# Decoder layer: windowed self-attention, cross-attention and quantised gated feed-forward

A Trainium2 kernel in raw Bass, and a series of changes to it. Each change is traced through the code, then its result is given.

The attention block runs one `body` per iteration from -2 to 34, with its stages LOAD, PREP, SELF, MID, CROSS and END working on batches i + 2 down to i - 3. Each iteration has eight slots, and in each slot `pe` issues score, transpose and weighted-value matmuls plus the projection and transpose jobs that `JOBS` names. For most jobs `act` writes a high part from PSUM and raises `s_hi`, and `dve` finishes the job and raises `s_got`; before a job `pe` waits on the `s_got` of the job that `job_before` finds in the same list of `BANK_JOBS`. `sp` runs the loads, stores and SBUF-to-SBUF copies into `q_dup`, `k_both`, `k2_both`, `v` and `q2_dup` in its own program order, and counting semaphores join the engines. Later blocks compute the gated feed-forward network from scratch tensors in DRAM.

## The inputs

The reference program's inputs, by name, type and shape:

~~~text
x: float32 [32, 256, 256]
ctx_1024: float32 [32, 120, 256]
mask_1x1xSxS2_fk1: float32 [1, 1, 256, 120]
L0_attn_Wq: float32 [256, 256]
L0_attn_bq: float32 [256]
L0_attn_Wk: float32 [256, 256]
L0_attn_bk: float32 [256]
L0_attn_Wv: float32 [256, 256]
L0_attn_bv: float32 [256]
L0_attn_Wo: float32 [256, 256]
L0_attn_bo: float32 [256]
L0_xattn_Wq: float32 [256, 256]
L0_xattn_bq: float32 [256]
L0_xattn_Wk: float32 [256, 256]
L0_xattn_bk: float32 [256]
L0_xattn_Wv: float32 [256, 256]
L0_xattn_bv: float32 [256]
L0_xattn_Wo: float32 [256, 256]
L0_xattn_bo: float32 [256]
L0_ffn_w_gate: float32 [768, 256]
L0_ffn_w_up: float32 [768, 256]
L0_ffn_w_down: float32 [256, 768]
~~~

## The kernel

This version passes the check below. Parts that the changes do not touch are left out, as marked.

~~~python
from contextlib import ExitStack
import concourse.bass as bass
from concourse import mybir
F32 = mybir.dt.float32
F16 = mybir.dt.float16
BF16 = mybir.dt.bfloat16
ALU = mybir.AluOpType
ACT = mybir.ActivationFunctionType
AX = mybir.AxisListType
RMAX = bass.bass_isa.ReduceOp.max
P = 128
BATCH, SEQ, D = 32, 256, 256
HEADS = 16
HD = D // HEADS
NC = D // P
NT = SEQ // P
HU = 4
GROUPS = HEADS // HU
HALF = HU * HD
UNITS = NT * HEADS // HU
WIN = 64
NWIN = SEQ // WIN
CTX = 120
FF = 768
NM = FF // P
QBLOCK = 32
TOK = BATCH * SEQ
GRP = 512
NG = TOK // GRP
EPS = 1e-5
XN = 256.0
WS = 256.0
QK = 8.0
VS = 64.0
LOGIT = 1.0 / (QK * QK * HD ** 0.5)
SHIFT = 10.0
NEG = -1e30
MASK_SCALE = -1e9
MAGIC = 1.5 * 2.0 ** 23
QMAX = 32767.0
TINY = 1e-12
SIG = 65536.0
LOAD, PREP, SELF, MID, CROSS, END = 2, 1, 0, -1, -2, -3
JOBS = [["P1", "X1"], ["P2"], ["P3", "X2"], ["B1", "D1"], ["B2"], ["D2"], ["P4", "B3"], ["B4", "D3"]]
ORDER = [j for slot in JOBS for j in slot]
STAGE = {"P": PREP, "B": MID, "X": MID, "D": END}
FIRST_IT, LAST_IT = -LOAD, BATCH - 1 - END
LOOP_FROM, LOOP_TO = 4, BATCH - LOAD
class Iteration:
    def __init__(self, pair, parity):
        self.pair, self.parity = pair, parity
        self.i, self.fixed = pair * 2 + parity, isinstance(pair, int)
    def has(self, off):
        return not self.fixed or 0 <= self.i + off < BATCH
    def batch(self, off):
        return self.i + off
    def par(self, off):
        return (self.parity + off) % 2
    def nth(self, off):
        return self.pair + (self.parity + off) // 2
def pipeline(eng, body):
    for i in range(FIRST_IT, LOOP_FROM):
        body(Iteration(i // 2, i % 2))
    with eng.Fori(LOOP_FROM // 2, LOOP_TO // 2, 1) as pair:
        body(Iteration(pair, 0))
        body(Iteration(pair, 1))
    for i in range(LOOP_TO, LAST_IT + 1):
        body(Iteration(i // 2, i % 2))
def lag(stage, k, d):
    return (stage, k - d) if k >= d else (stage - 1, k - d + UNITS)
BANK_JOBS = [["P1", "P2", "X2", "D1", "D2", "B3", "D3"], ["X1", "P3", "B1", "B2", "P4", "B4"]]
def job_before(it, job):
    jobs = BANK_JOBS[0] if job in BANK_JOBS[0] else BANK_JOBS[1]
    n = jobs.index(job)
    for back in range(1, 8 * len(jobs)):
        name = jobs[(n - back) % len(jobs)]
        stage = STAGE[name[0]] + (n - back) // len(jobs)
        if it.has(stage):
            return name, stage
    return None
def decoder_kernel(nc, x, ctx_in, mask, w_self, b_self, w_cross, b_cross, w_gate, w_up, w_down, out):
    x_d = x.rearrange("b (t p) d -> b p t d", p=P)
    out_g = out.rearrange("b (t p) d -> (b t) p d", p=P)
    x1_d = nc.dram_tensor("x1_scratch", [BATCH, P, NT, D], F32, kind="Internal").ap()
    x2_d = nc.dram_tensor("x2_scratch", [BATCH, P, NT, D], F32, kind="Internal").ap()
    h_d = nc.dram_tensor("h_scratch", [BATCH, P, NC, SEQ], F32, kind="Internal").ap()
    raw_d = nc.dram_tensor("raw_scratch", [2, NG, NM, P, GRP], F32, kind="Internal").ap()
    o_d = nc.dram_tensor("o_scratch", [NG, NM, P, GRP], F32, kind="Internal").ap()
    top = ExitStack()
    with top:
        def sb(name, shape, dt=F32, ctx=top):
            return ctx.enter_context(nc.sbuf_tensor(name, shape, dt))
        def sem(name):
            return top.enter_context(nc.semaphore(name))
        banks = [top.enter_context(nc.psum_tensor(f"bank{n}", [P, 512], F32)) for n in range(8)]
# ... lines 96 to 99 left out
        S_H, I_H, S_U, C_U, S_G, C_G, S_P, C_P, S_O, C_O, RED, ALL, REAL = range(13)
        def st(n):
            return stats[:, n:n + 1]
# ... lines 103 to 107 left out
        SQ, SK, SV, SO, CQ, CK, CV, CO = range(8)
# ... lines 109 to 126 left out
        with ExitStack() as c0:
# ... lines 128 to 149 left out
            LOADED = 16 * (8 + 16 + 3 + 1)
            @block.gpsimd
            def _(pool):
# ... lines 153 to 175 left out
                step(pool.tensor_copy(mask_b[:, 1, :], mask_b[:, 0, :]))
                pool.memset(mask_b[0:64, 0, 0:WIN], NEG).then_inc(s_const, 1)
                step(pool.memset(k_blk[:, :, :, :, 0:WIN].rearrange("p a g h n -> p (a g h) n"), 0.0))
            @block.vector
# ... lines 180 to 299 left out
        A = Attention("self", SELF, P, 0, 2, 4)
        C = Attention("cross", CROSS, CTX, 1, 3, 5)
# ... lines 302 to 336 left out
        BLK, DUP, VCOPY = HU, 16 * 4, 16 * 2
        def unit(b, k):
            return b * UNITS + (k + 1)
        with nc.Block() as block:
            @block.sync
            def _(sp):
                def duplicate(dst, src, par, done):
                    for half_of_chunk in range(2):
                        rows = slice(HALF * half_of_chunk, HALF * (half_of_chunk + 1))
                        for side in range(2):
                            sp.dma_start(dst[HALF * side:HALF * (side + 1), par, half_of_chunk::2, :],
                                         src[rows, :, :]).then_inc(done, 16)
                def both_parts(dst, src, done):
                    for half_of_chunk in range(2):
                        rows = slice(HALF * half_of_chunk, HALF * (half_of_chunk + 1))
                        for part in range(2):
                            side = half_of_chunk if part == 0 else 1 - half_of_chunk
                            sp.dma_start(dst[HALF * side:HALF * (side + 1), half_of_chunk::2, :],
                                         src[rows, :, part, :]).then_inc(done, 16)
                def body(it):
                    if it.has(LOAD):
                        b = it.batch(LOAD)
                        if it.has(LOAD - 2):
                            sp.wait_ge(LN1.s_done, it.batch(LOAD - 2) + 1)
                        sp.dma_start(x_in[:, it.par(LOAD), :, :], x_d[b]).then_inc(s_x[it.par(LOAD)], 16)
                    if it.has(SELF):
                        b = it.batch(SELF)
                        if it.has(SELF - 1):
                            sp.wait_ge(s_job["X1"], it.batch(SELF - 1) + 1)
                        sp.dma_start(ctx_sb[:, :], ctx_in[b]).then_inc(s_ctx, 16)
                    if it.has(MID):
                        b = it.batch(MID)
                        if it.has(MID - 1):
                            sp.wait_ge(s_got["B2"], it.batch(MID - 1) + 1)
                        sp.dma_start(x_mid[:, :, :], x_d[b]).then_inc(s_xm, 16)
                    if it.has(END):
                        b = it.batch(END)
                        sp.wait_ge(s_x1w, 16 * (b + 1))
                        sp.dma_start(x1_back[:, :, :], x1_d[b]).then_inc(s_x1b, 16)
                    if it.has(PREP):
                        b, par = it.batch(PREP), it.par(PREP)
                        if it.has(PREP - 2):
                            sp.wait_ge(A.s_scores, unit(b - 2, UNITS - 1))
                        sp.wait_ge(s_hi["P2"], b + 1)
                        duplicate(q_dup, q_hi, par, s_qdup)
                    if it.has(MID):
                        b = it.batch(MID)
                        if it.has(MID - 1):
                            sp.wait_ge(s_k2blk, BLK * b)
                        sp.wait_ge(s_got["X2"], b + 1)
                        both_parts(k2_both, k2_t, s_k2both)
                    if it.has(PREP):
                        b = it.batch(PREP)
                        if it.has(PREP - 1):
                            sp.wait_ge(s_kblk, BLK * b)
                        sp.wait_ge(s_got["P3"], b + 1)
                        both_parts(k_both, k_t, s_kboth)
                    if it.has(MID):
                        b, par = it.batch(MID), it.par(MID)
                        sp.wait_ge(s_got["B2"], b + 1)
                        sp.dma_start(x1_d[b], x1[:, :, :]).then_inc(s_x1w, 16)
                    if it.has(END):
                        b = it.batch(END)
                        sp.wait_ge(s_got["D2"], b + 1)
                        sp.dma_start(x2_d[b], x2[:, :, :]).then_inc(s_x2w, 16)
                    if it.has(PREP):
                        b, par = it.batch(PREP), it.par(PREP)
                        sp.wait_ge(s_got["P4"], b + 1)
                        sp.dma_start(v[0:WIN, par, 1, 1, :, :], v[WIN:P, par, 0, 0, :, :]).then_inc(s_vwin, 16)
                        sp.dma_start(v[WIN:P, par, 1, :, :, :], v[0:WIN, par, 0, :, :, :]).then_inc(s_vwin, 16)
                    if it.has(MID):
                        b, par = it.batch(MID), it.par(MID)
                        sp.wait_ge(s_hi["B4"], b + 1)
                        duplicate(q2_dup, q2_hi, par, s_q2dup)
                    if it.has(END):
                        b = it.batch(END)
                        sp.wait_ge(s_hi["D3"], b + 1)
                        sp.dma_start(h_d[b], h_t[:, :, :]).then_inc(s_hw, 16)
                pipeline(sp, body)
                sp.wait_ge(s_x1w, 16 * BATCH)
                sp.wait_ge(s_x2w, 16 * BATCH)
                sp.wait_ge(s_hw, 16 * BATCH)
            @block.tensor
            def _(pe):
                def product(dst, lhs, rhs, first=True, last=True):
                    pe.matmul(dst, lhs[0], rhs[0], start=first, stop=False)
                    pe.matmul(dst, lhs[1], rhs[0], start=False, stop=False)
                    return pe.matmul(dst, lhs[0], rhs[1], start=False, stop=last)
                def parts(t):
                    return t(0), t(1)
# ... lines 427 to 440 left out
                def scores_self(it, k):
                    b, par = it.batch(SELF), it.par(SELF)
                    t, g = divmod(k, GROUPS)
                    if k == 0:
                        pe.wait_ge(s_got["P2"], b + 1)
                        pe.wait_ge(s_qdup, DUP * (b + 1))
                        pe.wait_ge(s_kblk, BLK * (b + 1))
                    if k or it.has(SELF - 1):
                        pe.wait_ge(A.s_u, unit(b, k - 1))
                    pe.matmul(A.s_bank[:, :], ident_b[:, :],
                              mask_b[:, t, :].unsqueeze(1).to_broadcast([P, HU, P]), start=True, stop=False)
                    for j in range(2):
                        w = 2 * t + j
                        tok = slice(t * P + WIN * j, t * P + WIN * (j + 1))
                        last = logits(A.s_bank[WIN * j:WIN * (j + 1), :], q_dup[:, par, g, tok],
                                      q_lo[:, par, :, tok], k_blk[:, par, :, :, WIN * w:WIN * w + P], g, False)
                    last.then_inc(A.s_scores, 1)
                def scores_cross(it, k):
                    b, par = it.batch(CROSS), it.par(CROSS)
                    t, g = divmod(k, GROUPS)
                    if k == 0:
                        pe.wait_ge(s_got["B4"], b + 1)
                        pe.wait_ge(s_q2dup, DUP * (b + 1))
                        pe.wait_ge(s_k2blk, BLK * (b + 1))
                    if k or it.has(CROSS - 1):
                        pe.wait_ge(C.s_y, unit(b, k - 1))
                    tok = slice(t * P, (t + 1) * P)
                    logits(C.s_bank[:, 0:HU * CTX], q2_dup[:, par, g, tok], q2_lo[:, par, :, tok],
                           k2_blk[:, par, :, :, :], g, True).then_inc(C.s_scores, 1)
                def transposes(att_, it, k):
                    off, kk = lag(att_.stage, k, 1)
                    if not it.has(off):
                        return
                    b = it.batch(off)
                    pe.wait_ge(att_.s_u, unit(b, kk))
                    if kk or it.has(off - 1):
                        pe.wait_ge(att_.s_hi, unit(b, kk - 1))
                        pe.wait_ge(att_.s_p32, unit(b, kk - 1))
                    n = att_.keys
                    for q in range(HU):
                        last = pe.transpose(att_.t_bank[0:n, q * P:(q + 1) * P],
                                            att_.u[:, kk % 2, q * n:(q + 1) * n], ident[:, :])
                    last.then_inc(att_.s_t, 1)
                def weighted_values(att_, it, k):
                    off, kk = lag(att_.stage, k, 3)
                    if not it.has(off):
                        return
                    b, par = it.batch(off), it.par(off)
                    t, g = divmod(kk, GROUPS)
                    if att_ is A and kk == 0:
                        pe.wait_ge(s_vwin, VCOPY * (b + 1))
                    pe.wait_ge(att_.s_hi, unit(b, kk))
                    pe.wait_ge(att_.s_lo, unit(b, kk))
                    if g == 0 and (t or it.has(off - 1)):
                        pe.wait_ge(att_.s_o, b * NT + t)
                    for q in range(HU):
                        hd = HU * g + q
                        for j in range(2 if att_ is A else 1):
                            rows = slice(WIN * j, WIN * (j + 1)) if att_ is A else slice(0, P)
                            cols = slice(q * P + rows.start, q * P + rows.stop)
                            if att_ is A:
                                vw = v[:, par, 1 - j, t, hd, :]
                                vh, vl = vw[:, 0:HD + 1], vw[:, HD + 1:]
                            else:
                                vh, vl = v2_hi[:, par, hd, :], v2_lo[:, par, hd, :]
                            hi = att_.p_hi[0:att_.keys, kk % 4, cols]
                            lo = att_.p_lo[0:att_.keys, kk % 4, cols]
                            dst = att_.o_bank[rows, hd * (HD + 1):(hd + 1) * (HD + 1)]
                            pe.matmul(dst, hi, vh, start=True, stop=False)
                            pe.matmul(dst[:, 0:HD], hi, vl, start=False, stop=False)
                            last = pe.matmul(dst, lo, vh, start=False, stop=True)
                    last.then_inc(att_.s_pv, 1)
# ... lines 513 to 518 left out
                def job(it, name):
# ... lines 520 to 525 left out
                    if before:
                        pe.wait_ge(s_got[before[0]], it.batch(before[1]) + 1)
                    if name == "P1":
                        pe.wait_ge(LN1.s_done, b + 1)
                        last = transpose_tiles(bank, xn)
                    elif name in ("P2", "P3"):
                        if name == "P2":
                            pe.wait_ge(s_got["P1"], b + 1)
                        for m in range(NC):
                            last = project(bank[:, m * SEQ:(m + 1) * SEQ], SQ if name == "P2" else SK, True,
# ... lines 536 to 546 left out
                    elif name in ("B2", "D2"):
                        att_ = A if name == "B2" else C
                        pe.wait_ge(s_got[name[0] + "1"], b + 1)
                        for t in range(NT):
                            last = project(bank[:, t * D:(t + 1) * D], SO if name == "B2" else CO, False,
# ... lines 552 to 556 left out
                    elif name == "B4":
                        pe.wait_ge(s_got["B3"], b + 1)
                        for m in range(NC):
                            last = project(bank[:, m * SEQ:(m + 1) * SEQ], CQ, True,
                                           lambda c, hl: xn2_t[:, c, hl, :],
                                           slice(m * P, (m + 1) * P), ones16[:, 0, :])
                    elif name == "X1":
                        pe.wait_ge(s_ctx, 16 * (b + 1))
                        for c in range(NC):
                            last = pe.transpose(bank[:, c * CTX:(c + 1) * CTX], ctx_sb[:, c * P:(c + 1) * P],
                                                ident[0:CTX, 0:CTX])
                    elif name == "X2":
                        pe.wait_ge(s_got["X1"], b + 1)
                        for m in range(NC):
                            project(bank[:, m * CTX:(m + 1) * CTX], CK, True, lambda c, hl: ctx_t[:, c, hl, :],
                                    slice(m * P, (m + 1) * P), ones16[:, 1, 0:CTX])
                        last = project(bank[0:CTX, NC * CTX:NC * CTX + D], CV, False,
                                       lambda c, hl: ctx_t[:, c, hl, :], slice(0, D), ones16[:, 1, 0:CTX])
                    elif name == "D3":
                        pe.wait_ge(LN3.s_done, b + 1)
                        last = transpose_tiles(bank, h)
                    last.then_inc(s_job[name], 1)
                def body(it):
                    for k in range(UNITS):
                        if it.has(SELF):
                            scores_self(it, k)
                        if it.has(CROSS):
                            scores_cross(it, k)
                        for name in JOBS[k]:
                            job(it, name)
                        for att_ in (A, C):
                            transposes(att_, it, k)
                            weighted_values(att_, it, k)
                pe.wait_ge(s_init, 1)
                pipeline(pe, body)
            @block.scalar
            def _(act):
                def exps(att_, it, k):
                    off, kk = lag(att_.stage, k, 1)
                    if not it.has(off):
                        return
                    b, n = it.batch(off), att_.keys
                    act.wait_ge(att_.s_t, unit(b, kk))
                    if kk >= 4 or it.has(off - 1):
                        act.wait_ge(att_.s_pv, unit(b, kk - 4))
                    if kk >= 2 or it.has(off - 1):
                        act.wait_ge(att_.s_lo, unit(b, kk - 2))
                    act.activation(att_.p_hi[0:n, kk % 4, :], att_.t_bank[0:n, :], ACT.Exp).then_inc(att_.s_hi, 1)
                    act.activation(att_.p32[0:n, kk % 2, :], att_.t_bank[0:n, :], ACT.Exp).then_inc(att_.s_p32, 1)
                def cols(bank, n):
                    return bank[:, 0:NC * n].rearrange("p (c t) -> p c t", c=NC)
                def job(it, name):
                    off = STAGE[name[0]]
                    if not it.has(off) or name in ("B2", "D2"):
                        return
                    b, par, bank = it.batch(off), it.par(off), job_bank[name]
                    act.wait_ge(s_job[name], b + 1)
                    if name == "P1":
                        if it.has(off - 1):
                            act.wait_ge(s_job["P4"], b)
                        last = act.activation(xn_t[:, :, 0, :], cols(bank, SEQ), ACT.Copy)
                    elif name == "P2":
                        if it.has(off - 1):
                            act.wait_ge(s_qdup, DUP * b)
                            act.wait_ge(s_got["P2"], b)
                        last = act.activation(q_hi[:, :, :], cols(bank, SEQ), ACT.Copy, scale=QK / (XN * WS))
                    elif name == "P3":
                        if it.has(off - 1):
                            act.wait_ge(s_kboth, DUP * b)
                        last = act.activation(k_t[:, :, 0, :], cols(bank, SEQ), ACT.Copy, scale=QK / (XN * WS))
                    elif name == "P4":
                        if it.has(off - 2):
                            act.wait_ge(A.s_pv, unit(b - 2, UNITS - 1))
                        last = act.activation(v[:, par, 0, :, :, 0:HD],
                                              bank[:, :].rearrange("p (w h d) -> p w h d", w=2, h=HEADS),
                                              ACT.Copy, scale=VS / (XN * WS))
                    elif name in ("B1", "D1"):
                        att_ = A if name == "B1" else C
                        if it.has(off - 1):
                            act.wait_ge(s_job[name[0] + "2"], b)
                        last = act.activation(att_.o_t[:, :, 0, :], cols(bank, SEQ), ACT.Copy)
                    elif name == "B3":
                        if it.has(off - 1):
                            act.wait_ge(s_job["B4"], b)
                        last = act.activation(xn2_t[:, :, 0, :], cols(bank, SEQ), ACT.Copy)
                    elif name == "B4":
                        if it.has(off - 1):
                            act.wait_ge(s_q2dup, DUP * b)
                            act.wait_ge(s_got["B4"], b)
                        last = act.activation(q2_hi[:, :, :], cols(bank, SEQ), ACT.Copy, scale=QK / (XN * WS))
                    elif name == "X1":
                        if it.has(off - 1):
                            act.wait_ge(s_job["X2"], b)
                        last = act.activation(ctx_t[:, :, 0, :], cols(bank, CTX), ACT.Copy, scale=VS)
                    elif name == "X2":
                        if it.has(off - 1):
                            act.wait_ge(s_k2both, DUP * b)
                        if it.has(off - 2):
                            act.wait_ge(C.s_pv, unit(b - 2, UNITS - 1))
                        act.activation(k2_t[:, :, 0, :], cols(bank, CTX), ACT.Copy,
                                       scale=QK / (VS * WS)).then_inc(s_hi["X2"], 1)
                        last = act.activation(v2_hi[:, par, :, 0:HD],
                                              bank[0:CTX, NC * CTX:NC * CTX + D].rearrange("p (h d) -> p h d", h=HEADS),
                                              ACT.Copy, scale=VS / (VS * WS))
                    elif name == "D3":
                        if it.has(off - 1):
                            act.wait_ge(s_hw, 16 * b)
                        last = act.activation(h_t[:, :, :], cols(bank, SEQ), ACT.Copy)
                    last.then_inc(s_hi[name], 1)
                def block_diagonal(it, j):
                    if it.has(PREP):
                        b, par = it.batch(PREP), it.par(PREP)
                        if j == 0:
                            act.wait_ge(s_kboth, DUP * (b + 1))
                            if it.has(PREP - 2):
                                act.wait_ge(A.s_scores, unit(b - 2, UNITS - 1))
                        act.activation(k_blk[:, par, :, j, WIN:WIN + SEQ], k_both[:, :, :], ACT.Copy,
                                       scale=head_rows[:, j:j + 1]).then_inc(s_kblk, 1)
                    if it.has(MID):
                        b, par = it.batch(MID), it.par(MID)
                        if j == 0:
                            act.wait_ge(s_k2both, DUP * (b + 1))
                            if it.has(MID - 2):
                                act.wait_ge(C.s_scores, unit(b - 2, UNITS - 1))
                        act.activation(k2_blk[:, par, :, j, :], k2_both[:, :, :], ACT.Copy,
                                       scale=head_rows[:, j:j + 1]).then_inc(s_k2blk, 1)
                def body(it):
                    for k in range(UNITS):
                        for name in JOBS[k]:
                            job(it, name)
                        exps(A, it, k)
                        exps(C, it, k)
                        if k >= UNITS - HU:
                            block_diagonal(it, k - (UNITS - HU))
                act.wait_ge(s_init, 1)
                pipeline(act, body)
            @block.vector
            def _(dve):
                def wide(v, n):
                    return v.unsqueeze(2).to_broadcast([P, HU, n])
                def shifts(it, k):
                    r, t = k % 2, k // (UNITS // NT)
                    both = it.has(SELF), it.has(CROSS)
                    b, b2 = it.batch(SELF), it.batch(CROSS)
                    s3 = A.s_bank[:, :].rearrange("p (h n) -> p h n", h=HU)
                    y3 = C.y[:, r, :].rearrange("p (h n) -> p h n", h=HU)
                    if both[0]:
                        dve.wait_ge(A.s_scores, unit(b, k))
                        dve.tensor_reduce(out=A.mx[:, r, :], in_=s3, axis=AX.X, op=ALU.max).then_inc(A.s_max, 1)
                    if both[1]:
                        dve.wait_ge(C.s_scores, unit(b2, k))
                        if k >= 2 or it.has(CROSS - 1):
                            dve.wait_ge(C.s_u, unit(b2, k - 2))
# ... lines 710 to 728 left out
                    if both[1]:
                        dve.wait_ge(C.s_max, unit(b2, k))
                        dve.tensor_scalar(C.mshift[:, r, :], C.mx[:, r, :], SHIFT, None,
                                          ALU.subtract).then_inc(C.s_shift, 1)
                def normalise(it, k):
                    todo = []
                    for att_, job_name in ((A, "B1"), (C, "D1")):
                        off, kk = lag(att_.stage, k, 3)
                        if it.has(off) and kk % (UNITS // NT) == UNITS // NT - 1:
                            todo.append((att_, job_name, off, it.batch(off), kk // (UNITS // NT), kk))
                    o3 = {att_: att_.o_bank[:, 0:HEADS * (HD + 1)].rearrange("p (h d) -> p h d", h=HEADS)
                          for att_ in (A, C)}
                    for att_, job_name, off, b, t, kk in todo:
                        dve.wait_ge(att_.s_pv, unit(b, kk))
                        dve.reciprocal(att_.den[:, :], o3[att_][:, :, HD]).then_inc(att_.s_den, 1)
                    for att_, job_name, off, b, t, kk in todo:
                        dve.wait_ge(att_.s_den, b * NT + (t + 1))
                        if it.has(off - 1):
                            dve.wait_ge(s_job[job_name], b)
                        dve.tensor_tensor(att_.o[:, t, :].rearrange("p (h d) -> p h d", h=HEADS),
                                          o3[att_][:, :, 0:HD],
                                          att_.den[:, :].unsqueeze(2).to_broadcast([P, HEADS, HD]),
                                          ALU.mult).then_inc(att_.s_o, 1)
                def statistics(ln, src, b, scale):
                    for t in range(NT):
                        dve.bn_stats(ln.part[:, t, :], src[:, t, :]).then_inc(ln.s_part, 1)
# ... lines 755 to 767 left out
                def cols(bank, n):
                    return bank[:, 0:NC * n].rearrange("p (c t) -> p c t", c=NC)
                def low(dst, src, hi, scale):
                    return dve.scalar_tensor_tensor(out=dst, in0=src, scalar=scale, in1=hi,
                                                    op0=ALU.mult, op1=ALU.subtract)
                def job(it, name):
# ... lines 774 to 779 left out
                    else:
                        dve.wait_ge(s_hi[name], (2 * b + 2) if name == "X2" else (b + 1))
                    if name == "P1":
                        last = low(xn_t[:, :, 1, :], cols(bank, SEQ), xn_t[:, :, 0, :], 1.0)
                    elif name == "P2":
                        if it.has(off - 2):
                            dve.wait_ge(A.s_scores, unit(b - 2, UNITS - 1))
                        last = low(q_lo[:, par, :, :], cols(bank, SEQ), q_hi[:, :, :], QK / (XN * WS))
                    elif name == "P3":
# ... lines 789 to 796 left out
                    elif name in ("B2", "D2"):
                        src, dst = (x_mid, x1) if name == "B2" else (x1_back, x2)
                        dve.wait_ge(s_xm if name == "B2" else s_x1b, 16 * (b + 1))
                        if it.has(off - 1):
                            dve.wait_ge(s_x1w if name == "B2" else s_x2w, 16 * b)
                        last = dve.scalar_tensor_tensor(out=dst[:, :, :],
                                                        in0=bank[:, :].rearrange("p (t d) -> p t d", t=NT),
# ... lines 804 to 807 left out
                    elif name == "B4":
                        if it.has(off - 2):
                            dve.wait_ge(C.s_scores, unit(b - 2, UNITS - 1))
                        last = low(q2_lo[:, par, :, :], cols(bank, SEQ), q2_hi[:, :, :], QK / (XN * WS))
                    elif name == "X1":
                        last = low(ctx_t[:, :, 1, :], cols(bank, CTX), ctx_t[:, :, 0, :], VS)
                    elif name == "X2":
# ... lines 815 to 817 left out
                        last = low(k2_t[:, :, 1, :], cols(bank, CTX), k2_t[:, :, 0, :], QK / (VS * WS))
                    elif name == "D3":
                        last = dve.tensor_reduce(out=h_max[:, bass.ds(b, 1)], in_=bank[:, :], axis=AX.X, op=ALU.max,
                                                 apply_absolute_value=True)
                    last.then_inc(s_got[name], 1)
                    if name in ("B2", "D2"):
                        dve.wait_ge(s_got[name], b + 1)
                        if name == "B2":
                            statistics(LN2, x1, b, XN)
                        else:
                            statistics(LN3, x2, b, 1.0)
                def body(it):
                    for k in range(UNITS):
                        shifts(it, k)
                        for name in JOBS[k]:
                            job(it, name)
                        normalise(it, k)
                        if k == 0 and it.has(LOAD):
                            b = it.batch(LOAD)
                            dve.wait_ge(s_x[it.par(LOAD)], 16 * (it.nth(LOAD) + 1))
                            statistics(LN1, x_in[:, it.par(LOAD), :, :], b, XN)
                        if k == 1 and it.has(LOAD):
                            b = it.batch(LOAD)
                            if it.has(LOAD - 1):
                                dve.wait_ge(s_job["P1"], b)
                            apply_norm(LN1, xn, x_in[:, it.par(LOAD), :, :], b)
                        if k == 5 and it.has(MID):
                            b = it.batch(MID)
                            if it.has(MID - 1):
                                dve.wait_ge(s_job["B3"], b)
                            apply_norm(LN2, xn2, x1, b)
                        if k == 6 and it.has(END):
                            b = it.batch(END)
                            if it.has(END - 1):
                                dve.wait_ge(s_job["D3"], b)
                            apply_norm(LN3, h, x2, b)
                dve.memset(v[0:WIN, :, 1, 0, :, :], 0.0)
# ... lines 855 to 859 left out
            def _(pool):
# ... lines 861 to 872 left out
                def low_part(att_, it, k):
# ... lines 874 to 877 left out
                    pool.wait_ge(att_.s_p32, unit(b, kk))
                    pool.wait_ge(att_.s_hi, unit(b, kk))
                    if kk >= 4 or it.has(off - 1):
                        pool.wait_ge(att_.s_pv, unit(b, kk - 4))
                    pool.tensor_tensor(att_.p_lo[0:n, kk % 4, :], att_.p32[0:n, kk % 2, :], att_.p_hi[0:n, kk % 4, :],
                                       ALU.subtract).then_inc(att_.s_lo, 1)
                def body(it):
                    for k in range(UNITS):
                        low_part(A, it, k)
                        low_part(C, it, k)
                        if it.has(CROSS):
                            subtract_cross(it, k)
                        if k == 1 and it.has(LOAD):
                            rstd(LN1, it.batch(LOAD))
                        if k == 5 and it.has(MID):
                            rstd(LN2, it.batch(MID))
                        if k == 6 and it.has(END):
                            rstd(LN3, it.batch(END))
# ... lines 896 to 918 left out
        with ExitStack() as c1:
            GB = GRP // SEQ
# ... lines 921 to 925 left out
            MB = NM // 2
            NB = 2 * NM // MB
# ... lines 928 to 937 left out
            with nc.Block() as block:
# ... lines 939 to 988 left out
                    def body(g, par):
                        pe.wait_ge(s_xl, g + 1)
                        for m in range(M2):
                            bank = banks[(M2 * par + m) % 8]
                            if not isinstance(g, int) or g * M2 + m >= 8:
                                pe.wait_ge(s_copy, g * M2 + (m - 7))
                            for c in range(NC):
                                cols = slice(m * P, (m + 1) * P)
                                hi, lo = x_hi[:, par, :, c, :], x_lo[:, par, :, c, :]
                                pe.matmul(bank[:, :], w_gu_t[:, c, 0, cols], hi, start=c == 0, stop=False)
                                pe.matmul(bank[:, :], w_gu_t[:, c, 0, cols], lo, start=False, stop=False)
                                last = pe.matmul(bank[:, :], w_gu_t[:, c, 1, cols], hi, start=False, stop=c == NC - 1)
                            last.then_inc(s_raw, 1)
# ... lines 1002 to 1007 left out
                def _(act):
                    def body(g, par, first):
                        for m in range(M2):
                            q, j = divmod(m, MB)
                            act.wait_ge(s_raw, g * M2 + (m + 1))
                            if j == 0 and not first:
                                act.wait_ge(s_store[q], 16 * g)
                                act.wait_ge(s_rmax, (g - 1) * M2 + MB * (q + 1))
                            act.activation(stage[:, q, j, :], banks[(M2 * par + m) % 8][:, :],
                                           ACT.Copy).then_inc(s_copy, 1)
                    body(0, 0, True)
                    body(1, 1, False)
# ... lines 1020 to 1045 left out
        PM = NM // 2
        PIECES = 2 * NG
        W = PM * GRP
# ... lines 1049 to 1052 left out
        for with_up in (False, True):
            tag = "o" if with_up else "gate"
            with ExitStack() as c2:
# ... lines 1056 to 1086 left out
                with nc.Block() as block:
                    @block.sync
                    def _(sp):
                        def body(j, q, n):
                            if not isinstance(j, int):
                                sp.wait_ge(s_ut if with_up else s_gt, j - 1)
                            sp.dma_start(piece(g_in, n), gate_d[j]).then_inc(s_gl[n], 16)
                            if with_up:
                                sp.dma_start(piece(u_in, n), up_d[j]).then_inc(s_ul[n], 16)
                        two(sp, body)
                    @block.scalar
                    def _(act):
                        def sigmoid(j, n):
                            act.wait_ge(s_gn, j + 1)
                            if not isinstance(j, int) or j >= 2:
                                act.wait_ge(s_pr, j - 1)
                            act.activation(sg[:, n, :], g_n[:, n, :], ACT.Sigmoid, scale=st(S_G)).then_inc(s_sg, 1)
                        def body(j, q, n):
                            act.wait_ge(s_gl[n], 16 * (q + 1))
                            if not (isinstance(j, int) and j == 0):
                                act.wait_ge(s_gn, j)
                            act.activation(g_t[:, :], g_in[:, n, :], ACT.Identity, bias=magic[:, 0:1],
                                           scale=st(C_G)).then_inc(s_gt, 1)
                            if with_up:
                                act.wait_ge(s_ul[n], 16 * (q + 1))
                                if not (isinstance(j, int) and j == 0):
                                    act.wait_ge(s_un, j)
                                act.activation(u_t[:, :], u_in[:, n, :], ACT.Identity, bias=magic[:, 0:1],
                                               scale=st(C_U)).then_inc(s_ut, 1)
                            sigmoid(j, n)
                            if with_up and not (isinstance(j, int) and j == 0):
                                store(j - 1, 1 - n)
# ... lines 1119 to 1128 left out
                        def body(j, q, n):
                            pool.wait_ge(s_sq, j + 1)
                            if not isinstance(j, int) or j >= 2:
                                pool.wait_ge(s_fin, j - 1)
                            pool.tensor_tensor(prod[:, n, :], g_n[:, n, :], sg[:, n, :],
                                               ALU.mult).then_inc(s_pr, 1)
# ... lines 1135 to 1199 left out
        GT = GRP // P
        GB = GRP // SEQ
        with ExitStack() as c3:
# ... lines 1203 to 1222 left out
            with nc.Block() as block:
                @block.sync
                def _(sp):
                    def body(g, q, n, first):
                        if not first:
                            sp.wait_ge(s_ot, g - 1)
                        sp.dma_start(o_in[:, n, :, :], o_d[g].rearrange("m p t -> p m t")).then_inc(s_ol[n], 16)
                        if not first:
                            sp.wait_ge(s_y, (g - 1) * GT)
                        sp.dma_start(x2_in[:, n, :, :, :], x2_d[bass.ds(g * GB, GB)]
                                     .rearrange("b p t d -> p b t d")).then_inc(s_xl2[n], 16)
                    pairs(sp, body)
                @block.scalar
                def _(act):
                    def body(g, q, n, first):
                        act.wait_ge(s_ol[n], 16 * (q + 1))
                        if not (first and n == 0):
                            act.wait_ge(s_olo, g)
                        act.activation(o_t[:, :, :], o_in[:, n, :, :], ACT.Identity, bias=magic[:, 0:1],
                                       scale=st(C_O)).then_inc(s_ot, 1)
                        if not (first and n == 0):
                            store(g - 1, 1 - n)
# ... lines 1245 to 1288 left out
                    def body(g, q, n, first):
                        pe.wait_ge(s_olo, g + 1)
                        for t in range(GT):
                            if not first:
                                pe.wait_ge(s_y, (g - 2) * GT + (t + 1))
                            bank = banks[GT * n + t][:, 0:D]
                            for m in range(NM):
                                hi = o_hi[:, n, m, t * P:(t + 1) * P]
                                lo = o_lo[:, n, m, t * P:(t + 1) * P]
                                pe.matmul(bank, hi, w_down_t[:, m, 0, :], start=m == 0, stop=False)
                                pe.matmul(bank, lo, w_down_t[:, m, 0, :], start=False, stop=False)
                                last = pe.matmul(bank, hi, w_down_t[:, m, 1, :], start=False, stop=m == NM - 1)
                            last.then_inc(s_down, 1)
                    pairs(pe, body)
_SELF = ["L0_attn_Wq", "L0_attn_Wk", "L0_attn_Wv", "L0_attn_Wo"]
_SELF_B = ["L0_attn_bq", "L0_attn_bk", "L0_attn_bv", "L0_attn_bo"]
_CROSS = ["L0_xattn_Wq", "L0_xattn_Wk", "L0_xattn_Wv", "L0_xattn_Wo"]
_CROSS_B = ["L0_xattn_bq", "L0_xattn_bk", "L0_xattn_bv", "L0_xattn_bo"]
_FFN = ["L0_ffn_w_gate", "L0_ffn_w_up", "L0_ffn_w_down"]
def kernel(**inputs):
# ... lines 1309 to 1314 left out
    for name in ["x", "ctx_1024", "mask_1x1xSxS2_fk1"] + _SELF + _SELF_B + _CROSS + _CROSS_B + _FFN:
        a = _np.ascontiguousarray(inputs[name])
        arrays[f"in_{name}_dram"] = a
        aps[name] = nc.dram_tensor(f"in_{name}_dram", a.shape, _mybir.dt.from_np(a.dtype), kind="ExternalInput").ap()
    out = nc.dram_tensor("out_0_dram", (BATCH, SEQ, D), _mybir.dt.float32, kind="ExternalOutput").ap()
# ... lines 1320 to 1326 left out
~~~

## The check

Each version is built for the chip and then run in the instruction-level simulator with its race detector on. The run must end, and the outputs must be finite and agree with the reference within bounds. A version can fail by a data race (a PSUM bank conflict among them), a semaphore race, a deadlock, NaN or inf, wrong values, a read of memory that it has not written, or a refusal by the build. The simulator fills memory that was never written with NaN and refuses most reads of bytes that still belong to an earlier tile.

## Change 1, to the kernel above

~~~diff
--- before.py
+++ after.py
@@ -582,11 +582,12 @@
                             scores_self(it, k)
                         if it.has(CROSS):
                             scores_cross(it, k)
+                        weighted_values(A, it, k)
+                        weighted_values(C, it, k)
                         for name in JOBS[k]:
                             job(it, name)
-                        for att_ in (A, C):
-                            transposes(att_, it, k)
-                            weighted_values(att_, it, k)
+                        transposes(A, it, k)
+                        transposes(C, it, k)
                 pe.wait_ge(s_init, 1)
                 pipeline(pe, body)
             @block.scalar
@@ -641,7 +642,7 @@
                         last = act.activation(xn2_t[:, :, 0, :], cols(bank, SEQ), ACT.Copy)
                     elif name == "B4":
                         if it.has(off - 1):
-                            act.wait_ge(s_q2dup, DUP * b)
+                            act.wait_ge(s_q2dup, 4 * b)
                             act.wait_ge(s_got["B4"], b)
                         last = act.activation(q2_hi[:, :, :], cols(bank, SEQ), ACT.Copy, scale=QK / (XN * WS))
                     elif name == "X1":
~~~

The change issues `weighted_values` for A and C ahead of each slot's jobs on `pe`, keeps `transposes` after them, and sets the scalar engine's B4 wait on `s_q2dup` to `4 * b`. Two things are to be checked: whether every `duplicate` read of `q2_hi` for the previous batch finishes before B4 overwrites it, and whether the semaphores `weighted_values` waits on can be reached in its new position.

`q2_hi` is written by `act` in B4 and read by the four copies of `duplicate(q2_dup, q2_hi, par, s_q2dup)`, which add 16 each, 64 per batch. At b = 1 the edited wait asks for 4, which one copy alone could meet. Ahead of it, however, `act` waits on `s_job["B4"]` at b + 1. `pe` raises that in slot 7 of iteration b + 1. In slot 0 of the same iteration `scores_cross`, working on batch b - 1, waits on `s_q2dup` at `DUP * b`. All four reads have therefore landed before B4 writes, and the smaller wait meets a settled count.

`weighted_values` takes unit kk in slot kk + 3. `exps` raises its `s_hi` in slot kk + 1, and `low_part` needs that, `s_p32` and an `s_pv` four units older. `s_o` is awaited in slots 3 and 7 and raised by `normalise` in slots 2 and 6. `s_vwin`, awaited in slot 3, follows P4 of the preceding iteration. None of these sources sits behind a job that the call now precedes.

Verdict: it passes the check.

Result: the version passed the check.

## Change 2, on top of change 1

~~~diff
--- before.py
+++ after.py
@@ -41,9 +41,10 @@
 TINY = 1e-12
 SIG = 65536.0
 LOAD, PREP, SELF, MID, CROSS, END = 2, 1, 0, -1, -2, -3
-JOBS = [["P1", "X1"], ["P2"], ["P3", "X2"], ["B1", "D1"], ["B2"], ["D2"], ["P4", "B3"], ["B4", "D3"]]
+JOBS = [["P1", "X1"], ["P3"], ["P2"], ["B1", "D1"], ["X2", "B2"], ["D2"], ["P4", "B3"], ["B4", "D3"]]
 ORDER = [j for slot in JOBS for j in slot]
 STAGE = {"P": PREP, "B": MID, "X": MID, "D": END}
+BLOCKS_FROM = 3
 FIRST_IT, LAST_IT = -LOAD, BATCH - 1 - END
 LOOP_FROM, LOOP_TO = 4, BATCH - LOAD
 class Iteration:
@@ -68,7 +69,7 @@
         body(Iteration(i // 2, i % 2))
 def lag(stage, k, d):
     return (stage, k - d) if k >= d else (stage - 1, k - d + UNITS)
-BANK_JOBS = [["P1", "P2", "X2", "D1", "D2", "B3", "D3"], ["X1", "P3", "B1", "B2", "P4", "B4"]]
+BANK_JOBS = [["P1", "P3", "B1", "X2", "D2", "B3", "D3"], ["X1", "P2", "D1", "B2", "P4", "B4"]]
 def job_before(it, job):
     jobs = BANK_JOBS[0] if job in BANK_JOBS[0] else BANK_JOBS[1]
     n = jobs.index(job)
@@ -386,11 +387,11 @@
                         sp.wait_ge(s_got["X2"], b + 1)
                         both_parts(k2_both, k2_t, s_k2both)
                     if it.has(PREP):
-                        b = it.batch(PREP)
-                        if it.has(PREP - 1):
-                            sp.wait_ge(s_kblk, BLK * b)
-                        sp.wait_ge(s_got["P3"], b + 1)
-                        both_parts(k_both, k_t, s_kboth)
+                        b, par = it.batch(PREP), it.par(PREP)
+                        if it.has(PREP - 2):
+                            sp.wait_ge(A.s_scores, unit(b - 2, UNITS - 1))
+                        sp.wait_ge(s_hi["P2"], b + 1)
+                        duplicate(q_dup, q_hi, par, s_qdup)
                     if it.has(MID):
                         b, par = it.batch(MID), it.par(MID)
                         sp.wait_ge(s_got["B2"], b + 1)
@@ -642,7 +643,7 @@
                         last = act.activation(xn2_t[:, :, 0, :], cols(bank, SEQ), ACT.Copy)
                     elif name == "B4":
                         if it.has(off - 1):
-                            act.wait_ge(s_q2dup, 4 * b)
+                            act.wait_ge(s_q2dup, DUP * b)
                             act.wait_ge(s_got["B4"], b)
                         last = act.activation(q2_hi[:, :, :], cols(bank, SEQ), ACT.Copy, scale=QK / (XN * WS))
                     elif name == "X1":
@@ -664,31 +665,36 @@
                             act.wait_ge(s_hw, 16 * b)
                         last = act.activation(h_t[:, :, :], cols(bank, SEQ), ACT.Copy)
                     last.then_inc(s_hi[name], 1)
-                def block_diagonal(it, j):
-                    if it.has(PREP):
-                        b, par = it.batch(PREP), it.par(PREP)
-                        if j == 0:
-                            act.wait_ge(s_kboth, DUP * (b + 1))
-                            if it.has(PREP - 2):
-                                act.wait_ge(A.s_scores, unit(b - 2, UNITS - 1))
-                        act.activation(k_blk[:, par, :, j, WIN:WIN + SEQ], k_both[:, :, :], ACT.Copy,
-                                       scale=head_rows[:, j:j + 1]).then_inc(s_kblk, 1)
-                    if it.has(MID):
-                        b, par = it.batch(MID), it.par(MID)
-                        if j == 0:
-                            act.wait_ge(s_k2both, DUP * (b + 1))
-                            if it.has(MID - 2):
-                                act.wait_ge(C.s_scores, unit(b - 2, UNITS - 1))
-                        act.activation(k2_blk[:, par, :, j, :], k2_both[:, :, :], ACT.Copy,
-                                       scale=head_rows[:, j:j + 1]).then_inc(s_k2blk, 1)
+                def block_self(it, j):
+                    if not it.has(PREP):
+                        return
+                    b, par = it.batch(PREP), it.par(PREP)
+                    if j == 0:
+                        act.wait_ge(s_kboth, DUP * (b + 1))
+                        if it.has(PREP - 2):
+                            act.wait_ge(A.s_scores, unit(b - 2, UNITS - 1))
+                    act.activation(k_blk[:, par, :, j, WIN:WIN + SEQ], k_both[:, :, :], ACT.Copy,
+                                   scale=head_rows[:, j:j + 1]).then_inc(s_kblk, 1)
+                def block_cross(it, j):
+                    if not it.has(MID):
+                        return
+                    b, par = it.batch(MID), it.par(MID)
+                    if j == 0:
+                        act.wait_ge(s_k2both, DUP * (b + 1))
+                        if it.has(MID - 2):
+                            act.wait_ge(C.s_scores, unit(b - 2, UNITS - 1))
+                    act.activation(k2_blk[:, par, :, j, :], k2_both[:, :, :], ACT.Copy,
+                                   scale=head_rows[:, j:j + 1]).then_inc(s_k2blk, 1)
                 def body(it):
                     for k in range(UNITS):
                         for name in JOBS[k]:
                             job(it, name)
                         exps(A, it, k)
                         exps(C, it, k)
+                        if BLOCKS_FROM <= k < BLOCKS_FROM + HU:
+                            block_self(it, k - BLOCKS_FROM)
                         if k >= UNITS - HU:
-                            block_diagonal(it, k - (UNITS - HU))
+                            block_cross(it, k - (UNITS - HU))
                 act.wait_ge(s_init, 1)
                 pipeline(act, body)
             @block.vector
@@ -830,9 +836,9 @@
                 def body(it):
                     for k in range(UNITS):
                         shifts(it, k)
+                        normalise(it, k)
                         for name in JOBS[k]:
                             job(it, name)
-                        normalise(it, k)
                         if k == 0 and it.has(LOAD):
                             b = it.batch(LOAD)
                             dve.wait_ge(s_x[it.par(LOAD)], 16 * (it.nth(LOAD) + 1))
~~~

The change reorders `JOBS` and `BANK_JOBS`, edits a PREP step on `sp`, splits `block_diagonal` into `block_self` and `block_cross`, restores `DUP * b`, and runs `normalise` before the jobs. Two things are to be checked: whether P3, issued ahead of P2, reads `xn_t` only after both its parts are written, and whether `k_both` is filled and `s_kboth` reaches `DUP * (b + 1)` for `block_self`.

In the first list of `BANK_JOBS` P1 stands directly ahead of P3, so `pe` waits on `s_got["P1"]` at b + 1 before P3. `dve` raises it from the `low` that writes `xn_t[:, :, 1, :]` and takes part 0 as input after `s_hi["P1"]`. Both parts precede P3.

The call `both_parts(k_both, k_t, s_kboth)` is gone, and `sp` runs `duplicate(q_dup, q_hi, par, s_qdup)` twice per PREP. In iteration -1, batch 0, `it.has(PREP - 2)` and `it.has(MID)` are false, so the second pass waits only on `s_hi["P2"]` at 1, already met by the first. Its copies write the same rows and `par`, with no wait on `s_qdup` between. The Trainium skill, "DMA: Bandwidth & Descriptors", states that a later copy may finish writing before an earlier one on one queue. The writes of `q_dup` race; carrying equal bytes, this pair alone would not spoil values on a chip.

`s_kboth` also stays at 0, so `block_self` would hang at 64. That wait is in slot 3, after P2 in slot 2 has released both passes.

Verdict: it fails with a data race.

Result: the version failed with a data race.

~~~text
RaceCondition: Single-core race (core 0)
WRITE(q_dup) without proper synchronization with prior op WRITE(q_dup) that updates q_duplicated to 16, but this WRITE only waited on q_duplicated >= 0. Both are SDMA packets (numbered per (queue, engine) ring, over the whole run, in the order their producers registered them): prior is packets on HWDGE queue of SP (qSPDynamicHW) engines 0,1,2,3,4,5,6,7,8,9,10,11,12,13,14,15 (#30 on engine 0); current is packets on HWDGE queue of SP (qSPDynamicHW) engines 0,1,2,3,4,5,6,7,8,9,10,11,12,13,14,15 (#34 on engine 0): same ring (engine 0), but no packet from #30 up to (not including) #34 carries DMB o [cut]
[cut]
~~~

## Change 3, to the kernel above

~~~diff
--- before.py
+++ after.py
@@ -41,9 +41,10 @@
 TINY = 1e-12
 SIG = 65536.0
 LOAD, PREP, SELF, MID, CROSS, END = 2, 1, 0, -1, -2, -3
-JOBS = [["P1", "X1"], ["P2"], ["P3", "X2"], ["B1", "D1"], ["B2"], ["D2"], ["P4", "B3"], ["B4", "D3"]]
+JOBS = [["P1", "X1"], ["P3"], ["P2", "X2"], ["B1", "D1", "P4"], ["B2"], ["D2"], ["B3"], ["B4", "D3"]]
 ORDER = [j for slot in JOBS for j in slot]
 STAGE = {"P": PREP, "B": MID, "X": MID, "D": END}
+BLOCKS_FROM = 3
 FIRST_IT, LAST_IT = -LOAD, BATCH - 1 - END
 LOOP_FROM, LOOP_TO = 4, BATCH - LOAD
 class Iteration:
@@ -68,7 +69,7 @@
         body(Iteration(i // 2, i % 2))
 def lag(stage, k, d):
     return (stage, k - d) if k >= d else (stage - 1, k - d + UNITS)
-BANK_JOBS = [["P1", "P2", "X2", "D1", "D2", "B3", "D3"], ["X1", "P3", "B1", "B2", "P4", "B4"]]
+BANK_JOBS = [["P1", "P3", "X2", "D1", "B2", "B3", "D3"], ["X1", "P2", "B1", "P4", "D2", "B4"]]
 def job_before(it, job):
     jobs = BANK_JOBS[0] if job in BANK_JOBS[0] else BANK_JOBS[1]
     n = jobs.index(job)
@@ -374,6 +375,12 @@
                         sp.wait_ge(s_x1w, 16 * (b + 1))
                         sp.dma_start(x1_back[:, :, :], x1_d[b]).then_inc(s_x1b, 16)
                     if it.has(PREP):
+                        b = it.batch(PREP)
+                        if it.has(PREP - 1):
+                            sp.wait_ge(s_kblk, BLK * b)
+                        sp.wait_ge(s_got["P3"], b + 1)
+                        both_parts(k_both, k_t, s_kboth)
+                    if it.has(PREP):
                         b, par = it.batch(PREP), it.par(PREP)
                         if it.has(PREP - 2):
                             sp.wait_ge(A.s_scores, unit(b - 2, UNITS - 1))
@@ -386,11 +393,10 @@
                         sp.wait_ge(s_got["X2"], b + 1)
                         both_parts(k2_both, k2_t, s_k2both)
                     if it.has(PREP):
-                        b = it.batch(PREP)
-                        if it.has(PREP - 1):
-                            sp.wait_ge(s_kblk, BLK * b)
-                        sp.wait_ge(s_got["P3"], b + 1)
-                        both_parts(k_both, k_t, s_kboth)
+                        b, par = it.batch(PREP), it.par(PREP)
+                        sp.wait_ge(s_got["P4"], b + 1)
+                        sp.dma_start(v[0:WIN, par, 1, 1, :, :], v[WIN:P, par, 0, 0, :, :]).then_inc(s_vwin, 16)
+                        sp.dma_start(v[WIN:P, par, 1, :, :, :], v[0:WIN, par, 0, :, :, :]).then_inc(s_vwin, 16)
                     if it.has(MID):
                         b, par = it.batch(MID), it.par(MID)
                         sp.wait_ge(s_got["B2"], b + 1)
@@ -399,11 +405,6 @@
                         b = it.batch(END)
                         sp.wait_ge(s_got["D2"], b + 1)
                         sp.dma_start(x2_d[b], x2[:, :, :]).then_inc(s_x2w, 16)
-                    if it.has(PREP):
-                        b, par = it.batch(PREP), it.par(PREP)
-                        sp.wait_ge(s_got["P4"], b + 1)
-                        sp.dma_start(v[0:WIN, par, 1, 1, :, :], v[WIN:P, par, 0, 0, :, :]).then_inc(s_vwin, 16)
-                        sp.dma_start(v[WIN:P, par, 1, :, :, :], v[0:WIN, par, 0, :, :, :]).then_inc(s_vwin, 16)
                     if it.has(MID):
                         b, par = it.batch(MID), it.par(MID)
                         sp.wait_ge(s_hi["B4"], b + 1)
@@ -663,31 +664,36 @@
                             act.wait_ge(s_hw, 16 * b)
                         last = act.activation(h_t[:, :, :], cols(bank, SEQ), ACT.Copy)
                     last.then_inc(s_hi[name], 1)
-                def block_diagonal(it, j):
-                    if it.has(PREP):
-                        b, par = it.batch(PREP), it.par(PREP)
-                        if j == 0:
-                            act.wait_ge(s_kboth, DUP * (b + 1))
-                            if it.has(PREP - 2):
-                                act.wait_ge(A.s_scores, unit(b - 2, UNITS - 1))
-                        act.activation(k_blk[:, par, :, j, WIN:WIN + SEQ], k_both[:, :, :], ACT.Copy,
-                                       scale=head_rows[:, j:j + 1]).then_inc(s_kblk, 1)
-                    if it.has(MID):
-                        b, par = it.batch(MID), it.par(MID)
-                        if j == 0:
-                            act.wait_ge(s_k2both, DUP * (b + 1))
-                            if it.has(MID - 2):
-                                act.wait_ge(C.s_scores, unit(b - 2, UNITS - 1))
-                        act.activation(k2_blk[:, par, :, j, :], k2_both[:, :, :], ACT.Copy,
-                                       scale=head_rows[:, j:j + 1]).then_inc(s_k2blk, 1)
+                def block_self(it, j):
+                    if not it.has(PREP):
+                        return
+                    b, par = it.batch(PREP), it.par(PREP)
+                    if j == 0:
+                        act.wait_ge(s_kboth, DUP * (b + 1))
+                        if it.has(PREP - 2):
+                            act.wait_ge(A.s_scores, unit(b - 2, UNITS - 1))
+                    act.activation(k_blk[:, par, :, j, WIN:WIN + SEQ], k_both[:, :, :], ACT.Copy,
+                                   scale=head_rows[:, j:j + 1]).then_inc(s_kblk, 1)
+                def block_cross(it, j):
+                    if not it.has(MID):
+                        return
+                    b, par = it.batch(MID), it.par(MID)
+                    if j == 0:
+                        act.wait_ge(s_k2both, DUP * (b + 1))
+                        if it.has(MID - 2):
+                            act.wait_ge(C.s_scores, unit(b - 2, UNITS - 1))
+                    act.activation(k2_blk[:, par, :, j, :], k2_both[:, :, :], ACT.Copy,
+                                   scale=head_rows[:, j:j + 1]).then_inc(s_k2blk, 1)
                 def body(it):
                     for k in range(UNITS):
                         for name in JOBS[k]:
                             job(it, name)
                         exps(A, it, k)
                         exps(C, it, k)
+                        if BLOCKS_FROM <= k < BLOCKS_FROM + HU:
+                            block_self(it, k - BLOCKS_FROM)
                         if k >= UNITS - HU:
-                            block_diagonal(it, k - (UNITS - HU))
+                            block_cross(it, k - (UNITS - HU))
                 act.wait_ge(s_init, 1)
                 pipeline(act, body)
             @block.vector
~~~

The change reorders `JOBS`, `BANK_JOBS` and the `sp` copies, moving P3 ahead of P2 and P4 to an earlier slot, and splits `block_diagonal` into `block_self` and `block_cross`. Two things are to be checked: whether P3 reads `xn_t` only after the vector engine's P1 write is complete, and whether `sp` can issue the `k_both` copies without depending on work behind the `s_kboth` wait in `block_self`.

P1 and P3 are neighbours in the first list of `BANK_JOBS` and share stage PREP, so `job_before` hands P3 the same batch's P1. `pe` waits on `s_got["P1"]` at b + 1 in slot 1. `dve` raises that from the `low` that writes `xn_t[:, :, 1, :]` out of part 0, after `s_hi["P1"]`, so both parts exist. The lists also follow issue order, in slots 0, 1, 2, 3, 4, 6, 7 and 0, 2, 3, 3, 5, 7, so no wait names a later job.

`block_self` meets its `s_kboth` wait in slot 3. The `k_both` copies wait on `s_kblk` at `BLK * b`, supplied by the four increments of the preceding iteration, and on `s_got["P3"]` from slot 1. Of the `sp` steps ahead of them, the `ctx_sb` load needs X1 of slot 0, and the others need earlier iterations. The four copies then add 64, reaching `DUP * (b + 1)`. P4, now in slot 3, waits for `A.s_pv` of unit 7 of batch b - 2, which `pe` issues in slot 2.

Verdict: it passes the check.

Result: the version passed the check.

## Change 4, on top of change 3

~~~diff
--- before.py
+++ after.py
@@ -41,7 +41,7 @@
 TINY = 1e-12
 SIG = 65536.0
 LOAD, PREP, SELF, MID, CROSS, END = 2, 1, 0, -1, -2, -3
-JOBS = [["P1", "X1"], ["P3"], ["P2", "X2"], ["B1", "D1", "P4"], ["B2"], ["D2"], ["B3"], ["B4", "D3"]]
+JOBS = [["P1", "X1"], ["P3"], ["P2"], ["B1", "D1"], ["X2", "B2"], ["D2"], ["P4", "B3"], ["B4", "D3"]]
 ORDER = [j for slot in JOBS for j in slot]
 STAGE = {"P": PREP, "B": MID, "X": MID, "D": END}
 BLOCKS_FROM = 3
@@ -69,7 +69,7 @@
         body(Iteration(i // 2, i % 2))
 def lag(stage, k, d):
     return (stage, k - d) if k >= d else (stage - 1, k - d + UNITS)
-BANK_JOBS = [["P1", "P3", "X2", "D1", "B2", "B3", "D3"], ["X1", "P2", "B1", "P4", "D2", "B4"]]
+BANK_JOBS = [["P1", "P2", "X2", "D1", "D2", "B3", "D3"], ["X1", "P3", "B1", "B2", "P4", "B4"]]
 def job_before(it, job):
     jobs = BANK_JOBS[0] if job in BANK_JOBS[0] else BANK_JOBS[1]
     n = jobs.index(job)
@@ -380,12 +380,6 @@
                             sp.wait_ge(s_kblk, BLK * b)
                         sp.wait_ge(s_got["P3"], b + 1)
                         both_parts(k_both, k_t, s_kboth)
-                    if it.has(PREP):
-                        b, par = it.batch(PREP), it.par(PREP)
-                        if it.has(PREP - 2):
-                            sp.wait_ge(A.s_scores, unit(b - 2, UNITS - 1))
-                        sp.wait_ge(s_hi["P2"], b + 1)
-                        duplicate(q_dup, q_hi, par, s_qdup)
                     if it.has(MID):
                         b = it.batch(MID)
                         if it.has(MID - 1):
@@ -394,9 +388,10 @@
                         both_parts(k2_both, k2_t, s_k2both)
                     if it.has(PREP):
                         b, par = it.batch(PREP), it.par(PREP)
-                        sp.wait_ge(s_got["P4"], b + 1)
-                        sp.dma_start(v[0:WIN, par, 1, 1, :, :], v[WIN:P, par, 0, 0, :, :]).then_inc(s_vwin, 16)
-                        sp.dma_start(v[WIN:P, par, 1, :, :, :], v[0:WIN, par, 0, :, :, :]).then_inc(s_vwin, 16)
+                        if it.has(PREP - 2):
+                            sp.wait_ge(A.s_scores, unit(b - 2, UNITS - 1))
+                        sp.wait_ge(s_hi["P2"], b + 1)
+                        duplicate(q_dup, q_hi, par, s_qdup)
                     if it.has(MID):
                         b, par = it.batch(MID), it.par(MID)
                         sp.wait_ge(s_got["B2"], b + 1)
@@ -405,6 +400,11 @@
                         b = it.batch(END)
                         sp.wait_ge(s_got["D2"], b + 1)
                         sp.dma_start(x2_d[b], x2[:, :, :]).then_inc(s_x2w, 16)
+                    if it.has(PREP):
+                        b, par = it.batch(PREP), it.par(PREP)
+                        sp.wait_ge(s_got["P4"], b + 1)
+                        sp.dma_start(v[0:WIN, par, 1, 1, :, :], v[WIN:P, par, 0, 0, :, :]).then_inc(s_vwin, 16)
+                        sp.dma_start(v[WIN:P, par, 1, :, :, :], v[0:WIN, par, 0, :, :, :]).then_inc(s_vwin, 16)
                     if it.has(MID):
                         b, par = it.batch(MID), it.par(MID)
                         sp.wait_ge(s_hi["B4"], b + 1)
@@ -583,11 +583,12 @@
                             scores_self(it, k)
                         if it.has(CROSS):
                             scores_cross(it, k)
+                        weighted_values(A, it, k)
+                        weighted_values(C, it, k)
                         for name in JOBS[k]:
                             job(it, name)
-                        for att_ in (A, C):
-                            transposes(att_, it, k)
-                            weighted_values(att_, it, k)
+                        transposes(A, it, k)
+                        transposes(C, it, k)
                 pe.wait_ge(s_init, 1)
                 pipeline(pe, body)
             @block.scalar
@@ -835,9 +836,9 @@
                 def body(it):
                     for k in range(UNITS):
                         shifts(it, k)
+                        normalise(it, k)
                         for name in JOBS[k]:
                             job(it, name)
-                        normalise(it, k)
                         if k == 0 and it.has(LOAD):
                             b = it.batch(LOAD)
                             dve.wait_ge(s_x[it.par(LOAD)], 16 * (it.nth(LOAD) + 1))
~~~

The change moves X2 and P4 to later slots, regroups `BANK_JOBS`, reorders the `sp` copies, and runs `weighted_values` and `normalise` before each slot's jobs. Two things are to be checked: whether each `s_got` wait that `job_before` picks names a job `pe` has already issued, and whether P3 reads `xn_t` only after the vector engine's P1 write is complete.

The second list of `BANK_JOBS` follows `JOBS`: X1, P3, B1, B2, P4, B4 in slots 0, 1, 3, 4, 6, 7. The first list puts X2 ahead of D1, but D1 is issued in slot 3 and X2 in slot 4. From iteration 3, D1 waits on `s_got["X2"]` at i, for the X2 of batch i - 1 that the same `pe` issues one slot later. `pe` would then wait on itself.

Iteration -1, batch 0, comes earlier. P3's predecessor is X1, whose stage MID names batch -2; every further step back gives stage 0 or lower, so `job_before` returns `None`. The explicit wait on `s_got["P1"]` stands under `if name == "P2":`, and P2 is in slot 2. Scores, transposes and weighted values have no batch yet, so nothing holds `pe` between P1 and P3. `act` cannot begin `xn_t[:, :, 0, :]` until P1's last transpose raises `s_job["P1"]`, and `dve` writes part 1 after that. P3 reads `xn_t` bytes that neither has written, four iterations before D1 could block.

Verdict: it reads memory that it has not written, or goes out of bounds.

Result: the version read memory that it had not written, or went out of bounds.

~~~text
RuntimeError: Attempt to read data for sbuf tensor xn_t (id: 31) accessed memory that's potentially conflicting with
  - w_raw (line 93, 
~~~

## Change 5, on top of change 3

~~~diff
--- before.py
+++ after.py
@@ -41,7 +41,7 @@
 TINY = 1e-12
 SIG = 65536.0
 LOAD, PREP, SELF, MID, CROSS, END = 2, 1, 0, -1, -2, -3
-JOBS = [["P1", "X1"], ["P3"], ["P2", "X2"], ["B1", "D1", "P4"], ["B2"], ["D2"], ["B3"], ["B4", "D3"]]
+JOBS = [["P1", "X1"], ["P3"], ["P2"], ["B1", "D1"], ["X2", "B2"], ["D2"], ["P4", "B3"], ["B4", "D3"]]
 ORDER = [j for slot in JOBS for j in slot]
 STAGE = {"P": PREP, "B": MID, "X": MID, "D": END}
 BLOCKS_FROM = 3
@@ -69,7 +69,7 @@
         body(Iteration(i // 2, i % 2))
 def lag(stage, k, d):
     return (stage, k - d) if k >= d else (stage - 1, k - d + UNITS)
-BANK_JOBS = [["P1", "P3", "X2", "D1", "B2", "B3", "D3"], ["X1", "P2", "B1", "P4", "D2", "B4"]]
+BANK_JOBS = [["P1", "P3", "B1", "X2", "D2", "B3", "D3"], ["X1", "P2", "D1", "B2", "P4", "B4"]]
 def job_before(it, job):
     jobs = BANK_JOBS[0] if job in BANK_JOBS[0] else BANK_JOBS[1]
     n = jobs.index(job)
@@ -380,12 +380,6 @@
                             sp.wait_ge(s_kblk, BLK * b)
                         sp.wait_ge(s_got["P3"], b + 1)
                         both_parts(k_both, k_t, s_kboth)
-                    if it.has(PREP):
-                        b, par = it.batch(PREP), it.par(PREP)
-                        if it.has(PREP - 2):
-                            sp.wait_ge(A.s_scores, unit(b - 2, UNITS - 1))
-                        sp.wait_ge(s_hi["P2"], b + 1)
-                        duplicate(q_dup, q_hi, par, s_qdup)
                     if it.has(MID):
                         b = it.batch(MID)
                         if it.has(MID - 1):
@@ -394,9 +388,10 @@
                         both_parts(k2_both, k2_t, s_k2both)
                     if it.has(PREP):
                         b, par = it.batch(PREP), it.par(PREP)
-                        sp.wait_ge(s_got["P4"], b + 1)
-                        sp.dma_start(v[0:WIN, par, 1, 1, :, :], v[WIN:P, par, 0, 0, :, :]).then_inc(s_vwin, 16)
-                        sp.dma_start(v[WIN:P, par, 1, :, :, :], v[0:WIN, par, 0, :, :, :]).then_inc(s_vwin, 16)
+                        if it.has(PREP - 2):
+                            sp.wait_ge(A.s_scores, unit(b - 2, UNITS - 1))
+                        sp.wait_ge(s_hi["P2"], b + 1)
+                        duplicate(q_dup, q_hi, par, s_qdup)
                     if it.has(MID):
                         b, par = it.batch(MID), it.par(MID)
                         sp.wait_ge(s_got["B2"], b + 1)
@@ -405,6 +400,11 @@
                         b = it.batch(END)
                         sp.wait_ge(s_got["D2"], b + 1)
                         sp.dma_start(x2_d[b], x2[:, :, :]).then_inc(s_x2w, 16)
+                    if it.has(PREP):
+                        b, par = it.batch(PREP), it.par(PREP)
+                        sp.wait_ge(s_got["P4"], b + 1)
+                        sp.dma_start(v[0:WIN, par, 1, 1, :, :], v[WIN:P, par, 0, 0, :, :]).then_inc(s_vwin, 16)
+                        sp.dma_start(v[WIN:P, par, 1, :, :, :], v[0:WIN, par, 0, :, :, :]).then_inc(s_vwin, 16)
                     if it.has(MID):
                         b, par = it.batch(MID), it.par(MID)
                         sp.wait_ge(s_hi["B4"], b + 1)
@@ -583,11 +583,12 @@
                             scores_self(it, k)
                         if it.has(CROSS):
                             scores_cross(it, k)
+                        weighted_values(A, it, k)
+                        weighted_values(C, it, k)
                         for name in JOBS[k]:
                             job(it, name)
-                        for att_ in (A, C):
-                            transposes(att_, it, k)
-                            weighted_values(att_, it, k)
+                        transposes(A, it, k)
+                        transposes(C, it, k)
                 pe.wait_ge(s_init, 1)
                 pipeline(pe, body)
             @block.scalar
@@ -835,9 +836,9 @@
                 def body(it):
                     for k in range(UNITS):
                         shifts(it, k)
+                        normalise(it, k)
                         for name in JOBS[k]:
                             job(it, name)
-                        normalise(it, k)
                         if k == 0 and it.has(LOAD):
                             b = it.batch(LOAD)
                             dve.wait_ge(s_x[it.par(LOAD)], 16 * (it.nth(LOAD) + 1))
~~~

The change moves X2 and P4 to later slots, regroups `BANK_JOBS` to match, reorders the `sp` copies, and runs `weighted_values` and `normalise` before each slot's jobs. Two things are to be checked: whether `sp`, with the `k2_both` copies ahead of `q_dup`, can advance without a circular wait through `block_cross`, and whether `job_before` makes each job wait for its bank's preceding job in issue order.

On `sp` the `k2_both` copies wait on `s_k2blk` at `BLK * b`, supplied by `block_cross` in the preceding iteration, and on `s_got["X2"]` at b + 1. X2 is in slot 4, where `act` runs its jobs, then `exps`, then `block_cross`; its X2 writes therefore precede the `s_k2both` wait. Those writes need `s_k2both` at only `DUP * b` and `C.s_pv` of unit 7 of batch b - 2, issued by `pe` in slot 2. `q_dup` queues behind, but its first reader, `scores_self`, runs in the next iteration. The `k_both` copies still come first and need P3 of slot 1, ahead of `block_self` in slot 3. No circle closes.

The first list of `BANK_JOBS` is issued in slots 0, 1, 3, 4, 5, 6, 7 and the second in 0, 2, 3, 4, 6, 7. Each predecessor is already issued, and P1 and X1 wrap to D3 and B4 one iteration back. P3's predecessor is P1, so its wait on `s_got["P1"]` also covers `xn_t`.

Verdict: it passes the check.

Result: the version passed the check.
